# A change to a kernel

A Trainium2 kernel in Tile. Each change is traced through the code before it is run; then its result is given, and at the end why.

## The kernel

This version passes the check below.

~~~python
from contextlib import ExitStack, nullcontext
import concourse.bass as bass
import concourse.tile as tile
from concourse import mybir
from concourse.bass import ds
from concourse.masks import make_identity
from concourse._compat import with_exitstack
F32 = mybir.dt.float32
I32 = mybir.dt.int32
AF = mybir.ActivationFunctionType
ALU = mybir.AluOpType
AX = mybir.AxisListType
PSUM = bass.MemoryType.PSUM
DRAM = bass.MemoryType.DRAM
P = 128
D = 128
GT = 8
GE = GT * P
W = 128
WG = 512
GL = 4
NB = 4
EPS = 1e-5
@with_exitstack
def kernel_body(
    ctx: ExitStack,
    tc: tile.TileContext,
    n_edges: int,
    x: bass.AP,
    src_t: bass.AP,
    dst_t: bass.AP,
    ef_t: bass.AP,
    w_rel_t: bass.AP,
    w_root_t: bass.AP,
    b_rel: bass.AP,
    we1: bass.AP,
    be1: bass.AP,
    we2: bass.AP,
    be2: bass.AP,
    wn1: bass.AP,
    bn1: bass.AP,
    wn2: bass.AP,
    bn2: bass.AP,
    out: bass.AP,
):
    nc = tc.nc
    N = x.shape[0]
    EF = ef_t.shape[0]
    NT = src_t.shape[1]
    NG = NT // GT
    NW = -(-N // WG)
    assert NG <= 512 and N + W <= NW * WG
    batches = []
    n0 = 0
    while n0 < N:
        nt = min(NB, (N - n0) // P)
        rows = P if nt else N - n0
        nt = max(nt, 1)
        batches.append((n0, rows, nt))
        n0 += rows * nt
    const = ctx.enter_context(tc.tile_pool(name="const", bufs=1))
    state = ctx.enter_context(tc.tile_pool(name="state", bufs=1))
    dram = ctx.enter_context(tc.tile_pool(name="dram", bufs=1, space=DRAM))
    h0_d = dram.tile([N, D], F32, name="h0_d")
    h1_d = dram.tile([N, D], F32, name="h1_d")
    agg = state.tile([P, NW * WG], F32, name="agg")
    keep = state.tile([P, -(-N // P), D], F32, name="keep")
    src_sb = const.tile([P, NT], I32, name="src_sb")
    nc.sync.dma_start(out=src_sb, in_=src_t)
    def load(ap, name):
        t = const.tile(list(ap.shape), F32, name=name)
        nc.scalar.dma_start(out=t, in_=ap)
        return t
    w_root_sb = load(w_root_t, "w_root_sb")
    w_rel_sb = load(w_rel_t, "w_rel_sb")
    we1_sb, we2_sb = load(we1, "we1_sb"), load(we2, "we2_sb")
    wn1_sb, wn2_sb = load(wn1, "wn1_sb"), load(wn2, "wn2_sb")
    be1_sb, bn1_sb = load(be1, "be1_sb"), load(bn1, "bn1_sb")
    def load_rows(ap, name):
        t = const.tile([P, D], F32, name=name)
        nc.scalar.dma_start(out=t, in_=ap.to_broadcast([P, D]))
        return t
    b_rel_sb = load_rows(b_rel, "b_rel_sb")
    be2_sb = load_rows(be2, "be2_sb")
    bn2_sb = load_rows(bn2, "bn2_sb")
    ident = const.tile([P, P], F32, name="ident")
    make_identity(nc, ident)
    eps = const.tile([P, 1], F32, name="eps")
    nc.vector.memset(eps, EPS)
    ones_c = const.tile([P, 1], F32, name="ones_c")
    nc.vector.memset(ones_c, 1.0)
    ones_r = const.tile([1, P], F32, name="ones_r")
    nc.vector.memset(ones_r, 1.0)
    iota = const.tile([P, WG], F32, name="iota")
    nc.gpsimd.iota(
        iota, pattern=[[1, WG]], base=0, channel_multiplier=0,
        allow_small_or_imprecise_dtypes=True,
    )
    nc.vector.memset(agg, 0.0)
    base_i = const.tile([1, NG], I32, name="base_i")
    rel = const.tile([P, NG, GT], F32, name="rel")
    rest = const.tile([P, NG, GT], F32, name="rest")
    n_rest = const.tile([1, NG], I32, name="n_rest")
    any_rest = const.tile([1, 1], I32, name="any_rest")
    with (
        tc.tile_pool(name="setup", bufs=1) as sp,
        tc.tile_pool(name="setup_ps", bufs=1, space=PSUM) as pp,
    ):
        dst_i = sp.tile([P, NG, GT], I32, name="dst_i")
        nc.sync.dma_start(out=dst_i, in_=dst_t.rearrange("p (g t) -> p g t", t=GT))
        dst_f = sp.tile([P, NG, GT], F32, name="dst_f")
        nc.vector.tensor_copy(dst_f, dst_i)
        nc.vector.tensor_copy(base_i, dst_i[0:1, :, 0])
        base_f = sp.tile([1, NG], F32, name="base_f")
        nc.vector.tensor_copy(base_f, dst_i[0:1, :, 0])
        base_ps = pp.tile([P, NG], F32, name="base_ps")
        nc.tensor.matmul(base_ps, ones_r, base_f, start=True, stop=True)
        base_b = sp.tile([P, NG], F32, name="base_b")
        nc.vector.tensor_copy(base_b, base_ps)
        nc.vector.tensor_sub(rel, dst_f, base_b.unsqueeze(2).to_broadcast([P, NG, GT]))
        inside = sp.tile([P, NG, GT], F32, name="inside")
        nc.vector.tensor_scalar(inside, rel, 0.0, None, op0=ALU.is_ge)
        nc.vector.scalar_tensor_tensor(inside, rel, float(W), inside, op0=ALU.is_lt, op1=ALU.mult)
        gone = sp.tile([P, NG, GT], F32, name="gone")
        nc.vector.scalar_tensor_tensor(gone, dst_f, 1.0, inside, op0=ALU.add, op1=ALU.mult)
        nc.vector.tensor_sub(rest, dst_f, gone)
        left = sp.tile([P, NG, GT], F32, name="left")
        nc.vector.tensor_scalar(left, rest, 0.0, None, op0=ALU.is_ge)
        count = sp.tile([P, NG], F32, name="count")
        nc.vector.tensor_reduce(count, left, AX.X, ALU.add)
        count_ps = pp.tile([1, NG], F32, name="count_ps")
        nc.tensor.matmul(count_ps, ones_c, count, start=True, stop=True)
        nc.vector.tensor_copy(n_rest, count_ps)
        total = sp.tile([1, 1], F32, name="total")
        nc.vector.tensor_reduce(total, count_ps, AX.X, ALU.add)
        nc.vector.tensor_copy(any_rest, total)
    def norm_relu(pool, xt, rows, nt):
        st = pool.tile([P, NB, 6], F32, name="st")
        mv = pool.tile([P, NB, 2], F32, name="mv")
        for t in range(nt):
            nc.vector.bn_stats(st[:rows, t, :], xt[:rows, t, :])
            nc.vector.bn_aggr(mv[:rows, t, :], st[:rows, t, :])
        sd = pool.tile([P, NB], F32, name="sd")
        nc.scalar.activation(sd[:rows, :nt], mv[:rows, :nt, 1], AF.Sqrt, bias=eps[:rows])
        rs = pool.tile([P, NB], F32, name="rs")
        nc.vector.reciprocal(rs[:rows, :nt], sd[:rows, :nt])
        nm = pool.tile([P, NB], F32, name="nm")
        nc.vector.scalar_tensor_tensor(
            nm[:rows, :nt], mv[:rows, :nt, 0], -1.0, rs[:rows, :nt], op0=ALU.mult, op1=ALU.mult
        )
        h = pool.tile([P, NB, D], F32, name="h")
        for t in range(nt):
            nc.scalar.activation(
                h[:rows, t, :], xt[:rows, t, :], AF.Relu,
                bias=nm[:rows, t : t + 1], scale=rs[:rows, t : t + 1],
            )
        return h
    def rows_of(ap, n0, rows, nt):
        return ap[n0 : n0 + rows * nt, :].rearrange("(t p) d -> p t d", p=rows)
    def all_rows(t, rows, nt):
        return t.unsqueeze(1).to_broadcast([P, NB, D])[:rows, :nt, :]
    with (
        tc.tile_pool(name="n0", bufs=3) as np_,
        tc.tile_pool(name="n0_ps", bufs=2, space=PSUM) as pp,
    ):
        for n0, rows, nt in batches:
            t0 = n0 // P
            xt = np_.tile([P, NB, D], F32, name="xt")
            nc.sync.dma_start(out=xt[:rows, :nt, :], in_=rows_of(x, n0, rows, nt))
            h = norm_relu(np_, xt, rows, nt)
            nc.scalar.dma_start(out=rows_of(h0_d, n0, rows, nt), in_=h[:rows, :nt, :])
            tp = pp.tile([P, NB, P], F32, name="tp")
            for t in range(nt):
                nc.tensor.transpose(tp[:, t, :rows], h[:rows, t, :], ident[:rows, :rows])
            hT = np_.tile([P, NB, P], F32, name="hT")
            nc.scalar.copy(hT[:, :nt, :rows], tp[:, :nt, :rows])
            rp = pp.tile([P, NB, D], F32, name="rp")
            for t in range(nt):
                nc.tensor.matmul(rp[:rows, t, :], hT[:, t, :rows], w_root_sb, start=True, stop=True)
            nc.vector.tensor_add(
                xt[:rows, :nt, :], xt[:rows, :nt, :], all_rows(b_rel_sb, rows, nt)
            )
            nc.vector.tensor_add(
                keep[:rows, t0 : t0 + nt, :], rp[:rows, :nt, :], xt[:rows, :nt, :]
            )
    def gather(hs, h_d, idx, tiles):
        for t in range(tiles):
            nc.gpsimd.indirect_dma_start(
                out=hs[:, t, :], out_offset=None, in_=h_d,
                in_offset=bass.IndirectOffsetOnAxis(ap=idx[:, t : t + 1], axis=0),
            )
    def weigh(pool, pp, hs, ef, tiles):
        msg = pool.tile([P, GT, D], F32, name="msg")
        for c in range(0, tiles, NB):
            n = min(NB, tiles - c)
            hp = pp.tile([P, NB * P], F32, name="hp")
            nc.tensor.matmul(
                hp[:, : n * P], we1_sb, ef[:, c * P : (c + n) * P], start=True, stop=True
            )
            hid = pool.tile([P, NB * P], F32, name="hid")
            nc.scalar.activation(hid[:, : n * P], hp[:, : n * P], AF.Silu, bias=be1_sb)
            wp = pp.tile([P, NB, D], F32, name="wp")
            for t in range(n):
                nc.tensor.matmul(
                    wp[:, t, :], hid[:, t * P : (t + 1) * P], we2_sb, start=True, stop=True
                )
            nc.vector.tensor_add(msg[:, c : c + n, :], wp[:, :n, :], all_rows(be2_sb, P, n))
            nc.vector.tensor_mul(
                msg[:, c : c + n, :], msg[:, c : c + n, :], hs[:, c : c + n, :]
            )
        return msg
    def edges(h_d, weighted, tag):
        with (
            tc.tile_pool(name=f"e{tag}", bufs=3) as ep,
            tc.tile_pool(name=f"e{tag}_ps", bufs=2, space=PSUM) as pp,
        ):
            added = {}
            for g in range(NG):
                if g % GL == 0:
                    with tc.issue_after(added[g - GL]) if g else nullcontext():
                        _, firsts = nc.values_load_multi_w_load_instructions(
                            base_i[0:1, g : min(g + GL, NG)],
                            engines=[mybir.EngineType.DVE], min_val=0, max_val=N - 1,
                        )
                tiles = min(GT, -(-(n_edges - g * GE) // P))
                hs = ep.tile([P, GT, D], F32, name="hs", bufs=4)
                gather(hs, h_d, src_sb[:, g * GT : (g + 1) * GT], tiles)
                if weighted:
                    ef = ep.tile([EF, GE], F32, name="ef")
                    nc.sync.dma_start(
                        out=ef[:, : tiles * P], in_=ef_t[:, g * GE : g * GE + tiles * P]
                    )
                oh = ep.tile([P, GT, W], F32, name="oh", bufs=2)
                nc.vector.tensor_tensor(
                    oh[:, :tiles, :],
                    iota[:, :W].unsqueeze(1).to_broadcast([P, tiles, W]),
                    rel[:, g, :tiles].unsqueeze(2).to_broadcast([P, tiles, W]),
                    ALU.is_equal,
                )
                msg = weigh(ep, pp, hs, ef, tiles) if weighted else hs
                ap = pp.tile([P, W], F32, name="ap")
                for t in range(tiles):
                    nc.tensor.matmul(
                        ap, msg[:, t, :], oh[:, t, :], start=(t == 0), stop=(t == tiles - 1)
                    )
                window = agg[:, ds(firsts[g % GL], W)]
                added[g] = nc.vector.tensor_add(window, window, ap).ins
        with (
            tc.tile_pool(name=f"r{tag}", bufs=1) as ep,
            tc.tile_pool(name=f"r{tag}_ps", bufs=2, space=PSUM) as pp,
        ):
            some = nc.values_load(any_rest[0:1, 0:1], min_val=0, max_val=NT * P)
            with tc.If(some > 0):
                with tc.For_i(0, NG, 1) as g:
                    n = nc.values_load(n_rest[0:1, ds(g, 1)], min_val=0, max_val=GE)
                    with tc.If(n > 0):
                        idx = ep.tile([P, GT], I32, name="idx")
                        nc.sync.dma_start(out=idx, in_=src_t[:, ds(g * GT, GT)])
                        far = ep.tile([P, GT], F32, name="far")
                        nc.vector.tensor_copy(
                            far, rest.rearrange("p g t -> p (g t)")[:, ds(g * GT, GT)]
                        )
                        hs = ep.tile([P, GT, D], F32, name="hs")
                        gather(hs, h_d, idx, GT)
                        msg = hs
                        if weighted:
                            ef = ep.tile([EF, GE], F32, name="ef")
                            nc.sync.dma_start(out=ef, in_=ef_t[:, ds(g * GE, GE)])
                            msg = weigh(ep, pp, hs, ef, GT)
                        for w in range(NW):
                            off = ep.tile([P, GT], F32, name="off", bufs=2)
                            nc.vector.tensor_scalar_add(off, far, float(-w * WG))
                            oh = ep.tile([P, GT, WG], F32, name="oh")
                            nc.vector.tensor_tensor(
                                oh,
                                iota.unsqueeze(1).to_broadcast([P, GT, WG]),
                                off.unsqueeze(2).to_broadcast([P, GT, WG]),
                                ALU.is_equal,
                            )
                            ap = pp.tile([P, WG], F32, name="ap")
                            for t in range(GT):
                                nc.tensor.matmul(
                                    ap, msg[:, t, :], oh[:, t, :],
                                    start=(t == 0), stop=(t == GT - 1),
                                )
                            nc.vector.tensor_add(
                                agg[:, w * WG : (w + 1) * WG], agg[:, w * WG : (w + 1) * WG], ap
                            )
    edges(h0_d, False, 0)
    with (
        tc.tile_pool(name="n1", bufs=3) as np_,
        tc.tile_pool(name="n1_ps", bufs=2, space=PSUM) as pp,
    ):
        for n0, rows, nt in batches:
            t0 = n0 // P
            op = pp.tile([P, NB, D], F32, name="op")
            for t in range(nt):
                s = n0 + t * rows
                nc.tensor.matmul(op[:rows, t, :], agg[:, s : s + rows], w_rel_sb, start=True, stop=True)
            kt = keep[:rows, t0 : t0 + nt, :]
            nc.vector.tensor_add(kt, op[:rows, :nt, :], kt)
            h = norm_relu(np_, keep[:, t0 : t0 + nt, :], rows, nt)
            nc.sync.dma_start(out=rows_of(h1_d, n0, rows, nt), in_=h[:rows, :nt, :])
            nc.vector.tensor_add(kt, kt, h[:rows, :nt, :])
            nc.vector.tensor_add(kt, kt, all_rows(bn2_sb, rows, nt))
            nc.vector.memset(agg[:, n0 : n0 + rows * nt], 0.0)
    edges(h1_d, True, 1)
    with (
        tc.tile_pool(name="n2", bufs=3) as np_,
        tc.tile_pool(name="n2_ps", bufs=2, space=PSUM) as pp,
    ):
        for n0, rows, nt in batches:
            t0, m = n0 // P, rows * nt
            hp = pp.tile([P, NB * P], F32, name="hp")
            nc.tensor.matmul(hp[:, :m], wn1_sb, agg[:, n0 : n0 + m], start=True, stop=True)
            hid = np_.tile([P, NB * P], F32, name="hid")
            nc.scalar.activation(hid[:, :m], hp[:, :m], AF.Silu, bias=bn1_sb)
            op = pp.tile([P, NB, D], F32, name="op")
            for t in range(nt):
                nc.tensor.matmul(
                    op[:rows, t, :], hid[:, t * rows : (t + 1) * rows], wn2_sb, start=True, stop=True
                )
            ot = np_.tile([P, NB, D], F32, name="ot")
            nc.vector.tensor_add(
                ot[:rows, :nt, :], op[:rows, :nt, :], keep[:rows, t0 : t0 + nt, :]
            )
            nc.sync.dma_start(out=rows_of(out, n0, rows, nt), in_=ot[:rows, :nt, :])
def kernel(**inputs):
    import numpy as np
    import concourse.bacc as bacc
    from concourse.bass_utils import run_bass_kernel_spmd
    a = {k: np.asarray(v) for k, v in inputs.items()}
    n_edges = a["src"].shape[0]
    pad = -n_edges % GE
    def by_tile(v, fill):
        return np.pad(v, (0, pad), constant_values=fill).reshape(-1, P).T
    arrays = {
        "x": a["x"],
        "src_t": by_tile(a["src"], 0),
        "dst_t": by_tile(a["dst"], -1),
        "ef_t": np.pad(a["edge_attr_50"].T, ((0, 0), (0, pad))),
        "w_rel_t": a["L0_gnn_W_rel"].T,
        "w_root_t": a["L0_gnn_W_root"].T,
        "b_rel": a["L0_gnn_b_rel"].reshape(1, -1),
        "we1": a["L1_gnn_We1"],
        "be1": a["L1_gnn_be1"].reshape(-1, 1),
        "we2": a["L1_gnn_We2"],
        "be2": a["L1_gnn_be2"].reshape(1, -1),
        "wn1": a["L1_gnn_Wn1"],
        "bn1": a["L1_gnn_bn1"].reshape(-1, 1),
        "wn2": a["L1_gnn_Wn2"],
        "bn2": a["L1_gnn_bn2"].reshape(1, -1),
    }
    arrays = {f"in_{k}": np.ascontiguousarray(v) for k, v in arrays.items()}
    nc = bacc.Bacc("TRN2", target_bir_lowering=False, num_devices=1)
    args = [
        nc.dram_tensor(k, v.shape, mybir.dt.from_np(v.dtype), kind="ExternalInput").ap()
        for k, v in arrays.items()
    ]
    args.append(nc.dram_tensor("out_x", a["x"].shape, F32, kind="ExternalOutput").ap())
    with tile.TileContext(nc) as tc:
        kernel_body(tc, n_edges, *args)
    r = run_bass_kernel_spmd(nc, [arrays], core_ids=[0])
    return r.results[0]["out_x"]
~~~

## The check

Each version is built for the chip and then run in the instruction-level simulator with its race detector on. The run must end, and the outputs must be finite and agree with the reference within bounds. A version can fail by a data race, a semaphore race, a deadlock, NaN or inf, wrong values, a read of memory that it has not written, or a refusal by the build. The simulator fills memory that was never written with NaN and refuses most reads of bytes that still belong to an earlier tile. Tile gives a tile its slot at its first write; tiles of one tag take their slots in the order in which the code first writes them, while other ready work may be reordered; a deadlock over slots is found when the kernel is built. The race detector takes semaphore waits and drains, with what follows from them, as order. Queue order serves between TensorE's matmuls and transposes, except in the row-tile case below; on another engine it does not order a compute instruction's write after an earlier compute instruction's read, whatever the distance. It also counts as data races, when nothing orders them, two engines on one PSUM bank and 32-partition quadrant, reads included; two matmuls from different row tiles of one tiling mode into one bank and quadrant; and two Pool instructions in which different Q7 cores both read or both write the same 16 partitions, the cores being counted from each operand's start partition. A wait on an engine's compute instruction covers its earlier compute instructions. Most reads of SBUF or PSUM bytes last written under another tensor's name are refused, padding included.

## Change 1, to the kernel above

~~~diff
--- before.py
+++ after.py
@@ -1,4 +1,4 @@
-from contextlib import ExitStack, nullcontext
+from contextlib import ExitStack
 import concourse.bass as bass
 import concourse.tile as tile
 from concourse import mybir
@@ -20,6 +20,11 @@
 WG = 512
 GL = 4
 NB = 4
+HB = 6
+OB = 3
+EB = 2
+AB = 2
+WB = 3
 EPS = 1e-5
 @with_exitstack
 def kernel_body(
@@ -209,42 +214,164 @@
                 msg[:, c : c + n, :], msg[:, c : c + n, :], hs[:, c : c + n, :]
             )
         return msg
+    SEM = {k: tc.alloc_semaphore(f"s_{k}") for k in ("pe_hp", "pe_wp", "pe_ap", "act", "oh", "msg", "add")}
+    for i in range(HB):
+        for c in range(2):
+            SEM[f"hs{i}_{c}"] = tc.alloc_semaphore(f"s_hs{i}_{c}")
+    for i in range(EB):
+        SEM[f"ef{i}"] = tc.alloc_semaphore(f"s_ef{i}")
+    count = {k: 0 for k in SEM}
+    seen = {}
+    def at(engine, *needs):
+        for sem, n in needs:
+            if n > seen.get((engine, sem), 0):
+                seen[engine, sem] = n
+                engine.wait_ge(SEM[sem], n)
+    def inc(ins, sem, by=1):
+        ins.then_inc(SEM[sem], by)
+        count[sem] += by
+        return count[sem]
     def edges(h_d, weighted, tag):
+        halves = [(g, c) for g in range(NG) for c in range(2)]
+        tiles_of = {
+            (g, c): max(0, min(NB, -(-(n_edges - g * GE) // P) - c * NB)) for g, c in halves
+        }
+        halves = [k for k in halves if tiles_of[k]]
+        last = {g: c for g, c in halves}
         with (
-            tc.tile_pool(name=f"e{tag}", bufs=3) as ep,
-            tc.tile_pool(name=f"e{tag}_ps", bufs=2, space=PSUM) as pp,
+            tc.tile_pool(name=f"e{tag}", bufs=1) as ep,
+            tc.tile_pool(name=f"e{tag}_ps", bufs=1, space=PSUM) as pp,
         ):
-            added = {}
-            for g in range(NG):
-                if g % GL == 0:
-                    with tc.issue_after(added[g - GL]) if g else nullcontext():
-                        _, firsts = nc.values_load_multi_w_load_instructions(
-                            base_i[0:1, g : min(g + GL, NG)],
-                            engines=[mybir.EngineType.DVE], min_val=0, max_val=N - 1,
-                        )
-                tiles = min(GT, -(-(n_edges - g * GE) // P))
-                hs = ep.tile([P, GT, D], F32, name="hs", bufs=4)
-                gather(hs, h_d, src_sb[:, g * GT : (g + 1) * GT], tiles)
-                if weighted:
-                    ef = ep.tile([EF, GE], F32, name="ef")
-                    nc.sync.dma_start(
-                        out=ef[:, : tiles * P], in_=ef_t[:, g * GE : g * GE + tiles * P]
+            hs = [ep.tile([P, GT, D], F32, name=f"hs{i}") for i in range(HB)]
+            oh = [ep.tile([P, GT, W], F32, name=f"oh{i}") for i in range(OB)]
+            io = pp.tile([P, W], F32, name="io")
+            nc.vector.tensor_copy(io, iota[:, :W])
+            ap = [pp.tile([P, W], F32, name=f"ap{i}") for i in range(AB)]
+            if weighted:
+                ef = [ep.tile([EF, GE], F32, name=f"ef{i}") for i in range(EB)]
+                hid = [ep.tile([P, NB * P], F32, name=f"hid{i}") for i in range(2)]
+                hp = [pp.tile([P, NB * P], F32, name=f"hp{i}") for i in range(2)]
+                wp = [pp.tile([P, NB, D], F32, name=f"wp{i}") for i in range(WB)]
+            done = {}
+            def fetch(g):
+                for t in range(GT):
+                    c = t // NB
+                    if t - c * NB >= tiles_of.get((g, c), 0):
+                        continue
+                    if t == 0:
+                        at(nc.gpsimd, *(done["ap", g - HB],) if g >= HB else ())
+                    ins = nc.gpsimd.indirect_dma_start(
+                        out=hs[g % HB][:, t, :], out_offset=None, in_=h_d,
+                        in_offset=bass.IndirectOffsetOnAxis(
+                            ap=src_sb[:, g * GT + t : g * GT + t + 1], axis=0
+                        ),
                     )
-                oh = ep.tile([P, GT, W], F32, name="oh", bufs=2)
-                nc.vector.tensor_tensor(
-                    oh[:, :tiles, :],
-                    iota[:, :W].unsqueeze(1).to_broadcast([P, tiles, W]),
-                    rel[:, g, :tiles].unsqueeze(2).to_broadcast([P, tiles, W]),
+                    sem = f"hs{g % HB}_{c}"
+                    done["hs", g, c] = sem, inc(ins, sem, 16)
+            def load(g):
+                n = sum(tiles_of.get((g, c), 0) for c in range(2)) * P
+                if g >= EB:
+                    at(nc.sync, done["hp", g - EB, last[g - EB]])
+                ins = nc.sync.dma_start(out=ef[g % EB][:, :n], in_=ef_t[:, g * GE : g * GE + n])
+                done["ef", g] = f"ef{g % EB}", inc(ins, f"ef{g % EB}", 16)
+            def compare(g):
+                n = sum(tiles_of.get((g, c), 0) for c in range(2))
+                if g >= OB:
+                    at(nc.vector, done["ap", g - OB])
+                ins = nc.vector.tensor_tensor(
+                    oh[g % OB][:, :n, :],
+                    io.unsqueeze(1).to_broadcast([P, n, W]),
+                    rel[:, g, :n].unsqueeze(2).to_broadcast([P, n, W]),
                     ALU.is_equal,
                 )
-                msg = weigh(ep, pp, hs, ef, tiles) if weighted else hs
-                ap = pp.tile([P, W], F32, name="ap")
-                for t in range(tiles):
-                    nc.tensor.matmul(
-                        ap, msg[:, t, :], oh[:, t, :], start=(t == 0), stop=(t == tiles - 1)
+                done["oh", g] = "oh", inc(ins, "oh")
+            def hidden(i):
+                g, c = halves[i]
+                n = tiles_of[g, c] * P
+                at(nc.tensor, done["ef", g])
+                if i >= 2:
+                    at(nc.tensor, done["hid", i - 2])
+                ins = nc.tensor.matmul(
+                    hp[i % 2][:, :n], we1_sb, ef[g % EB][:, c * NB * P : c * NB * P + n],
+                    start=True, stop=True,
+                )
+                done["hp", g, c] = "pe_hp", inc(ins, "pe_hp")
+                if c == last[g] and g + EB < NG:
+                    load(g + EB)
+                at(nc.scalar, done["hp", g, c])
+                if i >= 2:
+                    at(nc.scalar, done["wp", i - 2])
+                ins = nc.scalar.activation(hid[i % 2][:, :n], hp[i % 2][:, :n], AF.Silu, bias=be1_sb)
+                done["hid", i] = "act", inc(ins, "act")
+            def weigh_half(i):
+                g, c = halves[i]
+                n = tiles_of[g, c]
+                at(nc.tensor, done["hid", i])
+                if i >= WB:
+                    at(nc.tensor, done["msg", i - WB])
+                for t in range(n):
+                    ins = nc.tensor.matmul(
+                        wp[i % WB][:, t, :], hid[i % 2][:, t * P : (t + 1) * P], we2_sb,
+                        start=True, stop=True,
                     )
-                window = agg[:, ds(firsts[g % GL], W)]
-                added[g] = nc.vector.tensor_add(window, window, ap).ins
+                done["wp", i] = "pe_wp", inc(ins, "pe_wp")
+                at(nc.vector, done["wp", i])
+                w = wp[i % WB][:, :n, :]
+                h = hs[g % HB][:, c * NB : c * NB + n, :]
+                nc.vector.tensor_add(w, w, all_rows(be2_sb, P, n))
+                at(nc.vector, done["hs", g, c])
+                ins = nc.vector.tensor_mul(h, w, h)
+                done["msg", i] = "msg", inc(ins, "msg")
+            def scatter(i):
+                g, c = halves[i]
+                at(nc.tensor, done["msg", i] if weighted else done["hs", g, c])
+                if c == 0:
+                    at(nc.tensor, done["oh", g])
+                    if g >= AB:
+                        at(nc.tensor, done["add", g - AB])
+                for t in range(tiles_of[g, c]):
+                    ins = nc.tensor.matmul(
+                        ap[g % AB], hs[g % HB][:, c * NB + t, :], oh[g % OB][:, c * NB + t, :],
+                        start=(c == 0 and t == 0), stop=(c == last[g] and t == tiles_of[g, c] - 1),
+                    )
+                if c == last[g]:
+                    done["ap", g] = "pe_ap", inc(ins, "pe_ap")
+            firsts = {}
+            def add(g):
+                if g % GL == 0:
+                    _, firsts[g // GL] = nc.values_load_multi_w_load_instructions(
+                        base_i[0:1, g : min(g + GL, NG)],
+                        engines=[mybir.EngineType.DVE], min_val=0, max_val=N - 1,
+                    )
+                at(nc.vector, done["ap", g])
+                window = agg[:, ds(firsts[g // GL][g % GL], W)]
+                ins = nc.vector.tensor_add(window, window, ap[g % AB])
+                done["add", g] = "add", inc(ins, "add")
+            with tc.tile_critical():
+                for g in range(min(HB, NG)):
+                    fetch(g)
+                for g in range(min(OB - 1, NG)):
+                    compare(g)
+                if weighted:
+                    for g in range(min(EB, NG)):
+                        load(g)
+                    for i in range(min(3, len(halves))):
+                        hidden(i)
+                        if i < 2:
+                            weigh_half(i)
+                for i, (g, c) in enumerate(halves):
+                    if c == 0 and g + OB - 1 < NG:
+                        compare(g + OB - 1)
+                    if c == last[g] and g:
+                        add(g - 1)
+                    if weighted and i + 3 < len(halves):
+                        hidden(i + 3)
+                    if weighted and i + 2 < len(halves):
+                        weigh_half(i + 2)
+                    scatter(i)
+                    if c == last[g] and g + HB < NG:
+                        fetch(g + HB)
+                add(NG - 1)
         with (
             tc.tile_pool(name=f"r{tag}", bufs=1) as ep,
             tc.tile_pool(name=f"r{tag}_ps", bufs=2, space=PSUM) as pp,
~~~

### Trace

1. The diff, hunk by hunk.
- Import: `nullcontext` is dropped.
- Constants: HB=6, OB=3, EB=2, AB=2, WB=3.
- New semaphores: seven compute ones, twelve `hs{i}_{c}`, two `ef{i}`. Helpers `at` (waits, cached in `seen`) and `inc` (counts). Counts run on across both `edges` calls.
- Main loop of `edges`: pools go to bufs=1 with fixed rings `hs`, `oh`, `ef`, `hid` in SBUF and `io`, `ap`, `hp`, `wp` in PSUM. `io` is a new PSUM copy of `iota`.
- The whole loop moves into `tc.tile_critical()`. Tile's automatic waits for that loop and the `issue_after` edge go away; only `at` and `inc` order it.
- The bias add now writes `wp` in place, and the product overwrites `hs` in place.

2. Space and operands. PSUM in the weighted call: `io` 1 bank, `ap` 2, `hp` 2, `wp` 3 ([P,4,128] fp32 = 2 KiB each). The total is 8 of 8 banks, and the `r1_ps` pool opens after this one closes. In SBUF per partition: `hs` 24 KiB, `oh` 12 KiB, `ef` 8 KiB, `hid` 4 KiB, 48 KiB in all. The old `e1` pool held 16+12+8+12+6 = 54 KiB, so use shrinks. Each VectorE instruction has at most one PSUM tensor input: `io` in the compare, `w` in the add and the multiply, `ap` in the window add. VectorE writes to PSUM are fp32, which is legal. `io` is written by `tensor_copy(io, iota[:, :W])` before the critical section, under Tile's tracking. `count = {...}` rebinds a name whose setup tile is no longer used.

3. Are the `done` keys defined when read? The sizes are not printed; take NG large with two halves per group, so half i is (i//2, i%2).
- At (g,0), `compare(g+2)` reads `done["ap", g-1]`, set by `scatter` at (g-1,1).
- At (g,0), `scatter` reads `done["add", g-2]`, set at (g-1,1) by `add(g-2)`.
- `hidden(i+3)` reads `done["hid", i+1]` and `done["wp", i+1]`; `weigh_half(i+1)` was traced at trip i-1, or in the prologue for i+1 ≤ 1.
- At i=1, `hidden(4)` is (2,0) and needs `done["ef", 2]`; `load(2)` ran inside `hidden(1)`.
- `at(nc.gpsimd, *(done["ap", g - HB],) if g >= HB else ())` stars the whole conditional, which gives one pair or none.
- A last group with one half has last[g]=0; both the `c == 0` and `c == last[g]` branches run on that trip, and `add(NG-1)` follows the loop.
All keys exist.

4. Deadlock? Every wait names a count returned by an `inc` traced earlier in the Python order, and each engine's stream follows that order. No wait points forward, so no cycle forms.

5. DMA semaphores. `hs0_0` gets 4×16 = 64 for g=0, and the consumer waits for 64. The next increments on it come from `fetch(6)`, behind `pe_ap >= 1`, which follows that wait (directly on TensorE, or through `msg` when weighted). The wait of 64 can be met only by those four gathers. `ef0` reaches 16 for g=0; `load(2)` waits for `pe_hp >= 2`, which is behind TensorE's wait on `ef0 >= 16`. Each compute semaphore has one incrementing engine, with the increment on the producing instruction. No semaphore race shows.

6. First call, unweighted, cross-engine order.
- `hs[g%6]`: gather, TensorE read behind `done["hs", g, c]`, refill behind `done["ap", g-6]`. Closed.
- `oh[g%3]`: read behind `done["oh", g]`, rewritten behind `at(nc.vector, done["ap", g - OB])`. Closed.
- `ap[g%2]`: read behind `done["ap", g]`, restarted behind `done["add", g - AB]`. Closed.

7. First call, VectorE against itself on `agg`. `add(g)` reads and writes `agg[:, ds(first, 128)]`. Is `add(0)` ordered before `add(1)`? VectorE waits only on `pe_ap` here. `add(0)` is traced at trip 3, `add(1)` at trip 5 behind `pe_ap >= 2`. That count comes from `scatter(3)`, whose waits are `hs1_1`, and at (1,0) `oh >= 2`; g=1 < AB, so there is no wait on `add`. For a middle trip, `add(g)` waits for `ap` of g, and TensorE waited for `done["add", g-2]` and `done["oh", g]`. `compare(g)` was traced at (g-2,0), ahead of `add(g-1)` at (g,1). So `add(g-2)` is ordered before `add(g)`, but `add(g-1)` is not. One VectorE instruction, `compare(g+2)`, lies between them. The Trainium skill, VectorE: DVE Perf Modes, states that one intervening instruction removed the stale read on the chip. The check, however, gives no queue order to a write after an earlier read at any distance. If the windows of neighbouring groups share columns, `add(g)` writes what `add(g-1)` read, unordered. The window starts come from `dst`, which is not printed. With sorted destinations they overlap whenever 1024 edges span under 128 nodes, so this race is likely but depends on data.

8. Second call, weighted, cross-engine order.
- `hp[i%2]`: rewritten behind `done["hid", i-2]`, read behind `done["hp", g, c]`.
- `hid[i%2]`: rewritten behind `done["wp", i-2]`, read behind `done["hid", i]`.
- `wp[i%3]`: rewritten behind `done["msg", i - WB]`, read behind `done["wp", i]`.
- `hs`: the multiply waits for the gathers, and `scatter` waits for `msg`; the refill waits for `pe_ap`, which follows `msg`.
Each ring slot has its own bank, so these waits also keep engines apart by bank.

9. Second call, neighbours in `weigh_half`. The lines are `nc.vector.tensor_add(w, w, all_rows(be2_sb, P, n))`, then `at(nc.vector, done["hs", g, c])`, then `nc.vector.tensor_mul(h, w, h)`. The add writes `wp0[:, :4, :]` for i=0 and the multiply reads the same bytes. Does anything order them? The add carries no `inc`, so no wait can name it. The wait between them is on the gather semaphore, which says nothing of the add and can be met already. No VectorE datapath instruction lies between the two. The Trainium skill, VectorE: DVE Perf Modes, warns that consecutive VectorE instructions without a semaphore can read the writer's output stale, and that the per-instruction flush is no fence. In the old `weigh`, Tile supplied this wait; inside `tile_critical` synchronisation is by hand. This read after write is unordered on the first half and on every later one, for any data.

10. Values. `ap` accumulates over both halves with `start` only at (c=0, t=0), alone in its bank. The VectorE write into `wp` is overwritten next time by `start=True` matmuls. The product w·h equals the old message. The register loads are interleaved, one per four groups, each directly before its first use. With correct order the values would match.

11. Weighing. No build refusal shows in the printed lines, with PSUM exactly full; keys, semaphores and cross-engine order close. The earliest fault in time is the unordered pair of `agg` window adds in the first call, which needs overlapping windows. The fault that holds for any data is the back-to-back write and read of `wp` in step 9. Both are same-engine data races on VectorE, so the run is expected to be stopped by the race detector with a data race.

Verdict before the run: it fails with a data race (chance of passing: 10 in 100).

### Result

The version failed with a data race.

~~~text
RaceCondition: Single-core race (core 0)
READ(agg_65) without proper synchronization with prior op WRITE(agg_65) which is DVE instruction #324, but this READ is only synchronized with DVE instructions through #321.
Prior Instruction I-1361 : DVE TensorTensor out=[dt.float32@agg_65_set:R[DVE_tmp_29224][[12800, 128], [1, 128]]] in=[dt.float32@agg_65_set:R[DVE_tmp_29224][[12800, 128], [1, 128]], dt.float32@ap0_1129_set:[[128, 128], [1, 128]]] op=AluOpType.add  update:S[s_add]++1
Current Instruction I-1401 : DVE TensorTensor out=[dt.float32@agg_65_set:R[DVE_tmp_29228][[12800, 128], [1, 128]]] in=[dt.float32@agg_65_set:R[DVE_tmp_29228][[12800, 128], [1, 128]], dt.float32@ap1_1130_set:[[128, 128], [1, 128]]] op=AluOpType.add  update:S[s_add]++1
~~~

## Trying a fix

Step 7 found this pair: likely `add(0)` (#324, `ap0`) before `add(1)` (`ap1`) on `agg_65`; #321 is likely `compare(1)`, reached through `oh >= 2`. A repair must make each `add` wait for its predecessor. Step 9's `wp` pair needs the same kind of wait.

~~~diff
--- before.py
+++ after.py
@@ -319,6 +319,6 @@
                 w = wp[i % WB][:, :n, :]
                 h = hs[g % HB][:, c * NB : c * NB + n, :]
-                nc.vector.tensor_add(w, w, all_rows(be2_sb, P, n))
-                at(nc.vector, done["hs", g, c])
+                ins = nc.vector.tensor_add(w, w, all_rows(be2_sb, P, n))
+                at(nc.vector, done["hs", g, c], ("msg", inc(ins, "msg")))
                 ins = nc.vector.tensor_mul(h, w, h)
                 done["msg", i] = "msg", inc(ins, "msg")
@@ -345,4 +345,6 @@
                     )
                 at(nc.vector, done["ap", g])
+                if g:
+                    at(nc.vector, done["add", g - 1])
                 window = agg[:, ds(firsts[g // GL][g % GL], W)]
                 ins = nc.vector.tensor_add(window, window, ap[g % AB])
~~~

Each window add now waits for the one before it, and each product waits for its bias add. Both waits name increments traced earlier on VectorE, so no cycle arises. `msg` rises by two per half, but every consumer uses the count returned after the product. No memory is added. The second call has not yet run under the check, so a fault hidden there, or at the boundary of the critical section, remains the main risk. Chance of passing: 83 in 100.

The patched version passed the check.

The run confirms that no further fault stops the patched version in the check; it was not run on a chip. The patch adds a wait to both unordered pairs. Neither hunk was tested alone, so the run does not show whether the check would have stopped at the `wp` pair; in the unweighted first call only the second hunk acts. The forecast's "every consumer uses the count returned after the product" is false of the product itself: it waits for the count returned after the bias add.

## Why change 1 failed

The deciding rule comes from the message: a VectorE read of `agg` after a VectorE write needs a wait or a drain that orders it after the write. The kernel before the change had these adds outside a critical section, where Tile generated the wait.

The check takes no intervening compute instruction as order. By the skill page of step 7, one intervening VectorE instruction removed the stale read. But no compare is traced between the last four adds of the unweighted call, so overlapping windows there could be read stale on a chip (not run).

The trace in hindsight. Step 7 decided it, though it argued from a write after a read; the message reports the read after the write of the same pair. Step 11 placed this race first in time but leaned on the `wp` pair of step 9, which the run did not report.

Step 7 is false in the index of "One VectorE instruction, `compare(g+2)`, lies between them". Between `add(g-1)` at (g,1) and `add(g)` at (g+1,1) stands `compare(g+3)`, traced at (g+1,0). The step speaks of a middle trip and does not follow the last adds, where the compare is skipped because the loop's test `g + OB - 1 < NG` fails.

Step 3 rested on unprinted sizes, and step 7's likelihood on sorted `dst`. The result settles that the pair is reported; how far the windows overlap is not shown.

To carry over. When a loop moves into `tc.tile_critical()` with hand-written waits, list, for each engine other than TensorE, every instruction that reads what an earlier one on that engine wrote, or writes what an earlier one read or wrote, in-place accumulations at register offsets included. Then find the wait or drain that orders the two; a wait on the earlier instruction, or, where that is a compute instruction, on a later compute instruction of the same engine, covers it. A ring wait on `add(g-2)` does not cover `add(g-1)`.
